# Pre-norm transformer block: linear attention, top-2 routed experts and a shared expert

A Trainium2 kernel in raw Bass, and a series of changes to it. Each change is traced through the code, then its result is given.

The kernel takes 4096 tokens in eight quads of 512 through a software-pipelined loop that normalizes them, applies linear attention, adds the residual, normalizes again and chooses two of 16 experts per token. GpSimd scatters each token's rows into per-expert regions of the DRAM tensor `routed`, and five turns of 16 blocks then load 128 rows each, run the expert's layers and scatter the scaled outputs into `results`. The shared expert runs beside this in 16 halves of 256 tokens: the tensor engine fills `pSG` and `pSU`, the scalar engine applies `Silu`, and the vector engine multiplies and later adds `pSD` into `X1`. Some halves run before the block loop, one in each later turn, and the rest after it. Each engine has its own program, and explicit semaphores alone order the engines and the transfers.

## The inputs

The reference program's inputs, by name, type and shape:

~~~text
L0_attn_x: float32 [16, 256, 128]
L0_attn_wq: float32 [128, 128]
L0_attn_wk: float32 [128, 128]
L0_attn_wv: float32 [128, 128]
L0_attn_wo: float32 [128, 128]
L0_attn_bo: float32 [128]
L0_ffn_router_w: float32 [16, 128]
L0_ffn_gate_up_w: float32 [16, 128, 256]
L0_ffn_down_w: float32 [16, 128, 128]
L0_ffn_shared_gate_w: float32 [256, 128]
L0_ffn_shared_up_w: float32 [256, 128]
L0_ffn_shared_down_w: float32 [128, 256]
~~~

## The kernel

This version passes the check below. Parts that the changes do not touch are left out, as marked.

~~~python
import concourse.bass as bass
from concourse import mybir
from contextlib import ExitStack
P = 128
D = 128
HEADS = 16
HD = D // HEADS
BATCHES, SEQ = 16, 256
TOKENS = BATCHES * SEQ
EXPERTS, TOP_K = 16, 2
EXP_DIM = 128
SHARED = 256
LN_EPS, ATT_EPS = 1e-5, 1e-6
QUAD = 4
QTOK = QUAD * P
NQ = TOKENS // QTOK
SPQ = QTOK // SEQ
RK = D + HEADS
REGION = TOKENS + P
REGION_BLOCKS = REGION // P
ROW = D + 2
SKIP = 1 << 20
PAIRS = TOP_K * TOKENS
MAX_BLOCKS = PAIRS // P + EXPERTS - 1
BODY = 16
TURNS = -(-MAX_BLOCKS // BODY)
BLOCKS = TURNS * BODY
HALF = 2 * P
HALVES = TOKENS // HALF
AHEAD = 5
AFTER = AHEAD + TURNS - 1
ACT_PADS = 6
LATER = 2
LEAD = 4
C_IDENT, C_TRI, C_MASK = 0, P, 2 * P
C_IOTA = C_MASK + RK
C_BASE = C_IOTA + EXPERTS
C_SLOT = C_BASE + EXPERTS
C_CUM = C_SLOT + 1
C_ALL = C_CUM + 2 * EXPERTS
W_Q, W_KV, W_O, W_R = 0, D, 3 * D, 4 * D
W_ALL = 4 * D + EXPERTS
F_EXP = 2 * EXP_DIM + D
F_SG = EXPERTS * F_EXP
F_SU = F_SG + SHARED
F_SD = F_SU + SHARED
F_ALL = F_SD + SHARED // P * D
def preln_block(nc, x, w_att, bo, w_ffn, consts, tokid, out):
    F32, BF16 = mybir.dt.float32, mybir.dt.bfloat16
    U32, I32 = mybir.dt.uint32, mybir.dt.int32
    ALU, ACT, AX = mybir.AluOpType, mybir.ActivationFunctionType, mybir.AxisListType
    x_v = x.rearrange("(q b p j) c -> q p b (j c)", b=SPQ, p=P, j=2)
    out_v = out.rearrange("(q b p j) c -> q p b (j c)", b=SPQ, p=P, j=2)
    with ExitStack() as ctx:
        def sb(name, shape, dt=F32):
            return ctx.enter_context(nc.sbuf_tensor(name, shape, dt))
        def pb(name, shape):
            return ctx.enter_context(nc.psum_tensor(name, shape, F32))
        def sem(name):
            return ctx.enter_context(nc.semaphore(name))
        routed = nc.dram_tensor("routed", ((EXPERTS + 1) * REGION, ROW), F32, kind="Internal").ap()
        results = nc.dram_tensor("results", (PAIRS, D), F32, kind="Internal").ap()
        res_v = results.rearrange("(k q b p j) c -> k q p b (j c)", k=TOP_K, b=SPQ, p=P, j=2)
        X = sb("X", [P, NQ * QTOK])
        X1 = sb("X1", [P, NQ * QTOK])
        ZT = sb("ZT", [P, NQ * QTOK])
        WA = sb("WA", [P, W_ALL])
        WF = sb("WF", [P, F_ALL])
        CN = sb("CN", [P, C_ALL])
        TOK = sb("TOK", [P, NQ * QUAD * TOP_K], U32)
# ... lines 71 to 80 left out
        XN = sb("XN", [P, 2, QUAD, D])
        XNT = sb("XNT", [P, 2, QTOK])
# ... lines 83 to 86 left out
        QF = sb("QF", [P, 2, QTOK])
        KF = sb("KF", [P, 2, QUAD, D])
        V = sb("V", [P, 2, QUAD, D + 4])
        KV = sb("KV", [P, SPQ, RK])
# ... lines 91 to 97 left out
        Z = sb("Z", [P, 2, QUAD, TOP_K, ROW])
# ... lines 99 to 107 left out
        ROWS = sb("ROWS", [P, 2, QUAD, TOP_K], U32)
# ... lines 109 to 121 left out
        XS = sb("XS", [P, BODY, ROW])
        Y = sb("Y", [P, BODY, D])
        xhT = sb("xhT", [P, 2, 2, P])
        sg = sb("sg", [P, 2, EXP_DIM])
        h = sb("h", [P, 2, EXP_DIM])
        sh_s = sb("sh_s", [P, 2 * HALF])
        sh_h = sb("sh_h", [P, 2 * HALF])
        YL = sb("YL", [P, NQ, TOP_K, QTOK])
        ysum = sb("ysum", [P, 2, QTOK])
        pT = pb("pT", [P, 512])
        pQ = pb("pQ", [P, 512])
        pKVN = pb("pKVN", [P, QUAD, 256])
        pKV = pb("pKV", [P, 2, 256])
        pN = pb("pN", [P, QUAD, 256])
        pZ = pb("pZ", [P, 512])
# ... lines 137 to 165 left out
        c_slot, c_slotk, c_rows = sem("c_slot"), sem("c_slotk"), sem("c_rows")
        c_ge, c_g1, c_pay = sem("c_ge"), sem("c_g1"), sem("c_pay")
        scat = [sem("scat0"), sem("scat1")]
        t_cnt, t_nba, t_nbb, t_nb, t_cum = sem("t_cnt"), sem("t_nba"), sem("t_nbb"), sem("t_nb"), sem("t_cum")
        t_v, t_tab, t_row, t_table, t_pad, t_pads = (sem("t_v"), sem("t_tab"), sem("t_row"),
                                                     sem("t_table"), sem("t_pad"), sem("t_pads"))
        xs = [sem(f"xs{j}") for j in range(BODY)]
        ysc = [sem(f"ysc{j}") for j in range(BODY)]
        s_T, s_xhT, s_gu, s_silu, s_h = sem("s_T"), sem("s_xhT"), sem("s_gu"), sem("s_silu"), sem("s_h")
        s_D, s_y = sem("s_D"), sem("s_y")
        h_gu, h_silu, h_h, h_d, h_add = sem("h_gu"), sem("h_silu"), sem("h_h"), sem("h_d"), sem("h_add")
        yl = [sem(f"yl{q}") for q in range(NQ)]
        c_sum, c_out, s_out = sem("c_sum"), sem("c_out"), sem("s_out")
        def wait(eng, semaphore, count):
            if not isinstance(count, int) or count > 0:
                eng.wait_ge(semaphore, count)
        def quad(t, q):
            return t[:, bass.ds(q * QTOK, QTOK)]
        def steps(eng, step):
            for s in range(4):
                step(s, s % 2)
            with eng.Fori(0, 1) as it:
                for u in range(2):
                    step(it * 2 + (4 + u), (4 + u) % 2)
            for s in range(6, NQ + 3):
                step(s, s % 2)
        def unit(u):
            return range(u * QUAD, (u + 1) * QUAD) if u < 2 else range((2 * u - 2) * QUAD, 2 * u * QUAD)
        def final(s):
            return isinstance(s, int) and s == NQ + 1
        def stats(s):
            return isinstance(s, int) and 0 < 2 * s < NQ
        def wait_apart(eng, semaphore, count):
            eng.wait_ge(semaphore, count)
            eng.sem_inc(waited, 1)
        def has(s, lag):
            return not isinstance(s, int) or 0 <= s - lag < NQ
        def values(eng, row, start, count, most):
            return nc.values_load_multi_w_load_instructions(
                row[0:1, bass.ds(start, count)], engines=(eng.engine,), min_val=0, max_val=most,
                skip_runtime_bounds_check_because="the table is clamped where it is made")[1]
        def pads(eng, first, count):
            for at in values(eng, pad_at, first, count, EXPERTS * REGION - P):
                eng.dma_start(routed[bass.ds(at, P), :], pad[:, :]).then_inc(t_pads, 16)
        block = ctx.enter_context(nc.Block())
        @block.sync
        def _(sp):
            sp.dma_start(quad(X, 0).rearrange("p (b f) -> p b f", b=SPQ), x_v[0]).then_inc(s_x, 16)
            sp.dma_start(bo_row[0:1, :], bo).then_inc(s_bo, 16)
            sp.wait_ge(s_x, 16)
            with sp.Fori(1, NQ) as q:
                sp.dma_start(quad(X, q).rearrange("p (b f) -> p b f", b=SPQ),
                             x_v[bass.ds(q, 1)].rearrange("o p b f -> (o p) b f")).then_inc(s_x, 16)
                wait_apart(sp, s_x, q * 16 + 16)
            sp.dma_start(WF[:, :], w_ffn).then_inc(s_wf, 16)
            sp.wait_ge(t_pad, 2)
            pads(sp, 0, EXPERTS - ACT_PADS)
            sp.dma_start(routed[EXPERTS * REGION:EXPERTS * REGION + P, :], pad[:, :]).then_inc(t_pads, 16)
            sp.wait_ge(t_pads, 16 * (EXPERTS + 1))
            for s_ in scat:
                sp.wait_ge(s_, 16 * QUAD * TOP_K * NQ // 2)
            sp.wait_ge(t_table, 2)
            def load(it):
                at = values(sp, table_b, it * BODY + LEAD, BODY, EXPERTS * REGION_BLOCKS)
                for j in range(BODY):
                    wait(sp, ysc[j], it * 16)
                    sp.dma_start(XS[:, j, :], routed[bass.ds(at[j] * P, P), :]).then_inc(xs[j], 16)
            load(0)
            with sp.Fori(1, TURNS) as it:
                load(it)
            for s_ in ysc:
                sp.wait_ge(s_, 16 * TURNS)
            for q in range(NQ):
                for k in range(TOP_K):
                    sp.dma_start(YL[:, q, k, :].rearrange("p (b f) -> p b f", b=SPQ), res_v[k, q]).then_inc(yl[q], 16)
            with sp.Fori(0, NQ) as q:
                wait_apart(sp, c_out, q + 1)
                sp.dma_start(out_v[bass.ds(q, 1)].rearrange("o p b f -> (o p) b f"),
                             quad(X1, q).rearrange("p (b f) -> p b f", b=SPQ)).then_inc(s_out, 16)
            sp.wait_ge(s_out, 16 * NQ)
        @block.gpsimd
        def _(pool):
            pool.wait_ge(s_bo_all, 2)
            bo_q = bo_all[:, :].unsqueeze(1).to_broadcast([P, QUAD, D])
            with pool.Fori(0, NQ) as q:
                pool.wait_ge(s_x, q * 16 + 16)
                nc.gpsimd.tensor_tensor(quad(X1, q).rearrange("p (t c) -> p t c", t=QUAD),
                                        quad(X, q).rearrange("p (t c) -> p t c", t=QUAD),
                                        bo_q, ALU.add).then_inc(s_xb, 1)
            def dispatch(q, par):
                pool.wait_ge(c_rows, q + 1)
                pool.wait_ge(c_pay, q + 1)
                wait_apart(pool, c_zdup, q + 1)
                for t in range(QUAD):
                    for k in range(TOP_K):
                        nc.gpsimd.indirect_dma_start(
                            routed, bass.IndirectOffsetOnAxis(ap=ROWS[:, par, t, k:k + 1], axis=0),
                            Z[:, par, t, k, :], None).then_inc(scat[par], 16)
            with pool.Fori(0, NQ // 2) as it:
                for par in range(2):
                    dispatch(it * 2 + par, par)
            with pool.Fori(0, TURNS) as it:
                for j in range(BODY):
                    if j % 2 == 0:
                        wait_apart(pool, s_y, it * BODY + (j + 2))
                    nc.gpsimd.indirect_dma_start(
                        results, bass.IndirectOffsetOnAxis(ap=XS[:, j, D:D + 1].bitcast(U32), axis=0),
                        Y[:, j, :], None, bounds_check=PAIRS - 1, oob_is_err=False).then_inc(ysc[j], 16)
            for q in range(NQ):
                pool.wait_ge(yl[q], 16 * TOP_K)
                if q >= 2:
                    pool.wait_ge(c_out, q - 1)
                nc.gpsimd.tensor_tensor(ysum[:, q % 2, :], YL[:, q, 0, :], YL[:, q, 1, :], ALU.add).then_inc(c_sum, 1)
        @block.scalar
        def _(act):
            act.dma_start(CN[:, :], consts).then_inc(s_cn, 16)
            act.dma_start(WA[:, :], w_att).then_inc(s_wa, 16)
            act.dma_start(TOK[:, :], tokid).then_inc(s_tok, 16)
            def rstd(mv, rs, aggr, ln, y, q, tiles=range(QUAD)):
                t = slice(tiles.start, tiles.stop)
                act.wait_ge(aggr, q + 1)
                nc.scalar.activation(rs[:, 0, t], mv[:, t, 1], ACT.Ln, bias=eps[:, 0:1]).then_inc(ln, 1)
                act.wait_ge(ln, q + 1)
                nc.scalar.activation(rs[:, 1, t], rs[:, 0, t], ACT.Exp, scale=-0.5).then_inc(y, 1)
            act.preload_act_table_set("natural_log_exp_and_others")
            rstd(a_mv, a_rs, a_aggr, a_ln, a_y, 0, unit(0))
            def norm1(q, par):
                if isinstance(q, int):
                    act.wait_ge(a_shift, q + 1 if q < 2 else q // 2 + 2)
                wait(act, a_T, q - 1)
                for t in range(QUAD):
                    i = nc.scalar.activation(XN[:, par, t, :], X[:, bass.ds(q * QTOK + t * D, D)], ACT.Identity,
                                             bias=a_rs[:, 5, bass.ds(q * QUAD + t, 1)],
                                             scale=a_rs[:, 4, bass.ds(q * QUAD + t, 1)])
                i.then_inc(a_norm, 1)
            norm1(0, 0)
            rstd(a_mv, a_rs, a_aggr, a_ln, a_y, 1, unit(1))
            def tokens_t(q, par):
                act.wait_ge(a_T, q + 1)
                wait(act, a_kv, q - 1)
                nc.scalar.copy(XNT[:, par, :], pT[:, :]).then_inc(a_xT, 1)
            tokens_t(0, 0)
            norm1(1, 1)
            def step(s, par):
# ... lines 310 to 349 left out
                if last:
                    q = s - 2
                    act.wait_ge(c_zT, q + 1)
                    nc.scalar.copy(quad(ZT, q), zT[:, :]).then_inc(c_zT2, 1)
            steps(act, step)
            def silu(n, j):
                act.wait_ge(s_gu, n + 1)
                wait(act, s_h, n - 1)
                nc.scalar.activation(sg[:, j % 2, :], pGU[j % 2][:, 0:EXP_DIM], ACT.Silu).then_inc(s_silu, 1)
            def scaled(n, j):
                act.wait_ge(s_D, n + 1)
                nc.scalar.activation(Y[:, j, :], pY, ACT.Copy, scale=XS[:, j, D + 1:D + 2]).then_inc(s_y, 1)
            def shared(i, pair=0):
                act.wait_ge(h_gu, i + 1)
                wait(act, h_h, i)
                nc.scalar.activation(sh_s[:, :], pSG[pair][:, :], ACT.Silu).then_inc(h_silu, 1)
            shared(0)
            act.wait_ge(t_pad, 2)
            for i in range(1, AHEAD):
                if i <= ACT_PADS // 2:
                    pads(act, EXPERTS - ACT_PADS + 2 * (i - 1), 2)
                shared(i, i % 2)
            def body(it, first):
                for j in range(BODY):
                    n = it * BODY + j
                    if not first and j == 5:
                        shared(it + (AHEAD - 1))
                    if not (first and j < 1):
                        silu(n - 1, (j - 1) % BODY)
                    if not (first and j < 4):
                        scaled(n - 4, (j - 4) % BODY)
            body(0, True)
            with act.Fori(1, TURNS) as it:
                body(it, False)
            silu(BLOCKS - 1, BODY - 1)
# ... lines 385 to 389 left out
        def _(dve):
# ... lines 391 to 398 left out
            nc.vector.memset(pad[:, D:D + 1].bitcast(U32), SKIP).then_inc(s_ones, 1)
            def bn_stats(src, at, stat, stats, tiles=range(QUAD)):
                for t in tiles:
                    i = nc.vector.bn_stats(stat[:, t, :], src[:, bass.ds(at + t * D, D)])
                i.then_inc(stats, 1)
            def bn_aggr(stat, mv, stats, aggr, q, tiles=range(QUAD)):
                wait_apart(dve, stats, q + 1)
                for t in tiles:
                    i = nc.vector.bn_aggr(mv[:, t, :], stat[:, t, :])
                i.then_inc(aggr, 1)
            def newton1(mv, rs, y, n1, q, tiles=range(QUAD)):
                t = slice(tiles.start, tiles.stop)
                dve.wait_ge(y, q + 1)
                nc.vector.scalar_tensor_tensor(rs[:, 2, t], mv[:, t, 1], LN_EPS, rs[:, 1, t], ALU.add, ALU.mult).then_inc(n1, 1)
            def newton2(rs, n1, n2, q, tiles=range(QUAD)):
                t = slice(tiles.start, tiles.stop)
                dve.wait_ge(n1, q + 1)
                nc.vector.scalar_tensor_tensor(rs[:, 3, t], rs[:, 2, t], -0.5, rs[:, 1, t], ALU.mult, ALU.mult).then_inc(n2, 1)
            def newton3(rs, n2, rstd, q, tiles=range(QUAD)):
                t = slice(tiles.start, tiles.stop)
                dve.wait_ge(n2, q + 1)
                nc.vector.scalar_tensor_tensor(rs[:, 4, t], rs[:, 3, t], 1.5, rs[:, 1, t], ALU.add, ALU.mult).then_inc(rstd, 1)
            def shift1(u):
                t = slice(unit(u).start, unit(u).stop)
                dve.wait_ge(a_rstd, u + 1)
                nc.vector.scalar_tensor_tensor(a_rs[:, 5, t], a_mv[:, t, 0], -1.0, a_rs[:, 4, t], ALU.mult, ALU.mult).then_inc(a_shift, 1)
            def residual(q):
                dve.wait_ge(b_wo, q + 1)
                dve.wait_ge(s_xb, q + 1)
                nc.vector.tensor_tensor(quad(X1, q), pO, quad(X1, q), ALU.add).then_inc(c_x1, 1)
            def norm2(q, par, turn):
                dve.wait_ge(c_rstd, q + 1)
                wait(dve, scat[par], turn)
                for t in range(QUAD):
                    i = nc.vector.tensor_scalar(Z[:, par, t, 0, 0:D], X1[:, bass.ds(q * QTOK + t * D, D)],
                                                c_mv[:, t, 0:1], c_rs[:, 4, t:t + 1], ALU.subtract, ALU.mult)
                i.then_inc(c_z, 1)
            def mask(q):
                dve.wait_ge(b_kv, q + 1)
                wait(dve, b_num, q)
                nc.vector.tensor_tensor(
                    KV[:, :, 0:D], pKV[:, :, 0:D],
                    CN[:, C_MASK:C_MASK + D].unsqueeze(1).to_broadcast([P, SPQ, D]), ALU.mult).then_inc(b_mask1, 1)
                nc.vector.tensor_tensor(
                    KV[:, :, D:RK], pKV[:, :, D:D + 1].to_broadcast([P, SPQ, HEADS]),
                    CN[:, C_MASK + D:C_MASK + RK].unsqueeze(1).to_broadcast([P, SPQ, HEADS]),
                    ALU.mult).then_inc(b_mask, 1)
            def attend1(q):
                dve.wait_ge(b_num, q + 1)
                nc.vector.tensor_scalar(den[:, :, :], pN[:, :, D:RK], ATT_EPS, None, ALU.add).then_inc(b_den, 1)
                dve.wait_ge(b_den, q + 1)
                nc.vector.reciprocal(rden[:, :, :], den[:, :, :]).then_inc(b_rden, 1)
            def attend2(q):
                dve.wait_ge(b_rden, q + 1)
                wait(dve, b_T, q)
                nc.vector.tensor_tensor(
                    att[:, :, :].rearrange("p t (h d) -> p t h d", d=HD),
                    pN[:, :, 0:D].rearrange("p t (h d) -> p t h d", d=HD),
                    rden[:, :, :].unsqueeze(3).to_broadcast([P, QUAD, HEADS, HD]), ALU.mult).then_inc(b_att, 1)
            def features_q(q, par):
                dve.wait_ge(a_eq, q + 1)
                wait(dve, b_num, q - 1)
                nc.vector.scalar_tensor_tensor(QF[:, par, :], pQ[:, :], 1.0, eq[:, :], ALU.add, ALU.max).then_inc(a_qf, 1)
            def features_k(q, par):
                dve.wait_ge(a_ek, q + 1)
                wait(dve, b_kv, q - 1)
                nc.vector.scalar_tensor_tensor(KF[:, par, :, :], pKVN[:, :, 0:D], 1.0, ek[:, :, :],
                                               ALU.add, ALU.max).then_inc(a_kf, 1)
            def route(q, par):
                wait_apart(dve, c_lg, q + 1)
# ... lines 469 to 477 left out
                dve.wait_ge(c_ge, q + 1)
                nc.vector.tensor_scalar(gate_1[:, :, :], gate_e[:, :, :], 1.0, None, ALU.add).then_inc(c_g1, 1)
                dve.wait_ge(c_idx, q + 1)
                nc.vector.tensor_tensor(
# ... lines 482 to 487 left out
                dve.wait_ge(c_oh, q + 1)
                nc.vector.tensor_tensor(chosen[:, :, :], onehot[:, :, 0, :], onehot[:, :, 1, :], ALU.add).then_inc(c_ch, 1)
                dve.wait_ge(c_ch, q + 1)
                with nc.allow_low_precision("counts up to 32 are exact in bfloat16"):
                    nc.vector.tensor_reduce(chosen_q[:, :], chosen[:, :, :].rearrange("p t e -> p e t"), AX.X, ALU.add).then_inc(c_chq, 1)
            def rows1(q):
                dve.wait_ge(c_rank, q + 1)
                nc.vector.tensor_tensor(
                    slot[:, :, :], pR,
                    CN[:, C_BASE:C_BASE + EXPERTS].unsqueeze(1).to_broadcast([P, QUAD, EXPERTS]), ALU.add).then_inc(c_slot, 1)
                dve.wait_ge(c_chq, q + 1)
                nc.vector.tensor_tensor(chosen_all[:, :], chosen_all[:, :], chosen_q[:, :], ALU.add).then_inc(c_cha, 1)
            def rows2(q):
                dve.wait_ge(c_slot, q + 1)
                nc.vector.tensor_tensor(slot_k[:, :, :, :], onehot[:, :, :, :],
                                        slot[:, :, :].unsqueeze(2).to_broadcast([P, QUAD, TOP_K, EXPERTS]),
                                        ALU.mult).then_inc(c_slotk, 1)
            def rows3(q, par):
                dve.wait_ge(c_slotk, q + 1)
                with nc.allow_low_precision("row numbers are whole and below 2 ** 24"):
                    nc.vector.tensor_reduce(ROWS[:, par, :, :], slot_k[:, :, :, :], AX.X, ALU.add).then_inc(c_rows, 1)
            def step(s, par):
                this, att_, last, tail, coming = has(s, 0), has(s, 1), has(s, 2), has(s, 3), has(s, -1)
                if last:
                    residual(s - 2)
                    wait_apart(dve, c_x1, s - 1)
                    bn_stats(X1, (s - 2) * QTOK, c_stat, c_stats)
                    bn_aggr(c_stat, c_mv, c_stats, c_aggr, s - 2)
# ... lines 516 to 555 left out
            def dve_turn(s, par):
                q = s - 2
                return (q - 1) * 64 if par == 1 else q * 64
            def statistics(u):
                wait_apart(dve, s_x, unit(u).stop // QUAD * 16)
                bn_stats(X, 0, a_stat, a_stats, unit(u))
                bn_aggr(a_stat, a_mv, a_stats, a_aggr, u, unit(u))
# ... lines 563 to 575 left out
            steps(dve, step)
            def transposed(n, j, rows=True, hid=True):
                a, b = (0 if rows else 1), (2 if hid else 1)
                dve.wait_ge(s_T, n + 1)
                wait(dve, s_D, n - 4)
                nc.vector.tensor_copy(xhT[:, j % 2, a:b, :], pXH[:, a:b, :]).then_inc(s_xhT, 1)
            def hidden(n, j):
                dve.wait_ge(s_silu, n + 1)
                nc.vector.tensor_tensor(h[:, j % 2, :], pGU[j % 2][:, EXP_DIM:2 * EXP_DIM], sg[:, j % 2, :],
                                        ALU.mult).then_inc(s_h, 1)
            def shared_h(i, pair=0):
                dve.wait_ge(h_silu, i + 1)
                wait(dve, h_d, i)
                nc.vector.tensor_tensor(sh_h[:, :], pSU[pair], sh_s[:, :], ALU.mult).then_inc(h_h, 1)
            def shared_add(i):
                dve.wait_ge(h_d, i + 1)
                x1 = X1[:, bass.ds(i * HALF, HALF)]
                nc.vector.tensor_tensor(x1, pSD, x1, ALU.add).then_inc(h_add, 1)
            dve.wait_ge(t_cnt, 1)
            cnt = pZ[0:EXPERTS, 0:P]
            nc.vector.tensor_scalar(nb_a[:, :], cnt, float(P - 1), None, ALU.add).then_inc(t_nba, 1)
            nc.vector.tensor_tensor(pad_at[0:1, :], pZ[0:1, 256:256 + EXPERTS], CN[0:1, C_BASE:C_BASE + EXPERTS],
                                    ALU.add).then_inc(t_pad, 1)
            dve.wait_ge(t_nba, 1)
            nc.vector.tensor_single_scalar(nb_b[:, :], nb_a[:, :], 7, ALU.arith_shift_right).then_inc(t_nbb, 1)
# ... lines 601 to 606 left out
            slot_id = CN[:, C_SLOT:C_SLOT + 1]
            nc.vector.tensor_scalar(before[:, :], cum, slot_id, None, ALU.is_le).then_inc(t_v, 1)
            dve.wait_ge(t_v, 1)
            nc.vector.tensor_tensor(before_nb[:, :], before[:, :], nbs, ALU.mult).then_inc(t_v, 1)
            nc.vector.tensor_reduce(blk[:, 0:1], before[:, :], AX.X, ALU.add).then_inc(t_v, 1)
            dve.wait_ge(t_v, 3)
            nc.vector.tensor_reduce(blk[:, 1:2], before_nb[:, :], AX.X, ALU.add).then_inc(t_v, 1)
            nc.vector.tensor_scalar(blk[:, 2:3], blk[:, 0:1], float(REGION_BLOCKS), slot_id, ALU.mult, ALU.add).then_inc(t_v, 1)
            nc.vector.tensor_scalar(table_f[:, 1:2], blk[:, 0:1], float(EXPERTS - 1), float(F_EXP), ALU.min, ALU.mult)
            dve.wait_ge(t_v, 5)
            nc.vector.tensor_scalar(table_f[:, 0:1], blk[:, 2:3], blk[:, 1:2], float(EXPERTS * REGION_BLOCKS),
                                    ALU.subtract, ALU.min).then_inc(t_tab, 1)
            shared_h(1, 1)
            shared_add(0)
            dve.wait_ge(t_row, 1)
            nc.vector.tensor_copy(table_b[0:1, LEAD:], pZ[0:1, P:2 * P])
            nc.vector.tensor_copy(table_e[0:1, LEAD:], pZ[0:1, 2 * P:3 * P]).then_inc(t_table, 1)
            for i in range(1, AHEAD):
                if i + 1 < AHEAD:
                    shared_h(i + 1, (i + 1) % 2)
                if i + 1 < AHEAD:
                    shared_add(i)
            def body(it, first):
                for j in range(BODY):
                    n = it * BODY + j
                    if not first and j == 6:
                        shared_h(it + (AHEAD - 1))
                    if j == (3 if first else 9):
                        shared_add(it + (AHEAD - 1))
                    transposed(n, j, hid=not (first and j < 3))
                    if not (first and j < 2):
                        hidden(n - 2, (j - 2) % BODY)
            body(0, True)
            with dve.Fori(1, TURNS) as it:
                body(it, False)
            for k in range(3):
                transposed(BLOCKS + k, k, rows=False)
                if k < 2:
                    hidden(BLOCKS - 2 + k, BODY - 2 + k)
            def total(q, par):
                dve.wait_ge(c_sum, q + 1)
                nc.vector.tensor_tensor(quad(X1, q), quad(X1, q), ysum[:, par, :], ALU.add).then_inc(c_out, 1)
            for i in range(AFTER, HALVES):
                shared_h(i, i % 2)
                if i > AFTER:
                    shared_add(i - 1)
                if i - AFTER >= LATER:
                    total(i - AFTER - LATER, (i - AFTER - LATER) % 2)
            shared_add(HALVES - 1)
            dve.wait_ge(h_add, HALVES)
            for q in range(HALVES - AFTER - LATER, NQ):
                total(q, q % 2)
        @block.tensor
        def _(pe):
            pe.wait_ge(s_ones, 2)
            pe.wait_ge(s_bo, 16)
            pe.wait_ge(s_cn, 16)
            pe.wait_ge(s_wa, 16)
            def shared_gu_part(i, part, pair=0):
                f, w0, bank = part // 2, (F_SG, F_SU)[part % 2], (pSG, pSU)[part % 2][pair]
                if part == 0:
                    wait(pe, h_h, i - 1 if isinstance(i, int) else i)
                l = nc.tensor.matmul(bank[:, f * HALF:(f + 1) * HALF], WF[:, w0 + f * P:w0 + (f + 1) * P],
                                     ZT[:, bass.ds(i * HALF, HALF)], start=True, stop=True)
                if part == 3:
                    l.then_inc(h_gu, 1)
            def shared_d_part(i, t):
                if t == 0:
                    pe.wait_ge(h_h, i + 1)
                    wait(pe, h_add, i)
                for f in range(2):
                    l = nc.tensor.matmul(pSD[:, t * D:(t + 1) * D],
                                         sh_h[:, f * HALF + t * P:f * HALF + (t + 1) * P],
                                         WF[:, F_SD + f * D:F_SD + (f + 1) * D], start=(f == 0), stop=(f == 1))
                if t == 1:
                    l.then_inc(h_d, 1)
            def shared_gu(i):
                for part in range(4):
                    shared_gu_part(i, part, i % 2)
            def shared_d(i):
                for t in range(2):
                    shared_d_part(i, t)
            def tokens_t(q, par):
                pe.wait_ge(a_norm, q + 1)
                wait(pe, a_xT, q)
                for t in range(QUAD):
                    i = nc.tensor.transpose(pT[:, t * P:(t + 1) * P], XN[:, par, t, :], ident)
                i.then_inc(a_T, 1)
            def step(s, par):
# ... lines 696 to 706 left out
                if has(s, 0):
                    pe.wait_ge(a_xT, s + 1)
                    wait(pe, a_qf, s)
                    nc.tensor.matmul(pQ[:, :], WA[:, W_Q:W_Q + D], XNT[:, par, :], start=True, stop=True).then_inc(a_q, 1)
                if has(s, 3):
                    q = s - 3
# ... lines 713 to 719 left out
                    nc.tensor.matmul(pR, ones[:, :], chosen_all[:, :].unsqueeze(1).to_broadcast([P, QUAD, EXPERTS]),
                                     start=False, stop=True).then_inc(c_rank, 1)
                if has(s, 1):
                    q = s - 1
                    pe.wait_ge(a_qf, q + 1)
                    pe.wait_ge(b_mask, q + 1)
                    wait(pe, b_att, q)
                    wait(pe, c_x1, q)
                    for t in range(QUAD):
                        i = nc.tensor.matmul(pN[:, t, 0:RK], QF[:, par1, t * P:(t + 1) * P], KV[:, t // 2, :],
                                             start=True, stop=True)
                    i.then_inc(b_num, 1)
                if has(s, 0):
                    wait(pe, a_kf, s)
                    wait(pe, a_v, s)
                    for t in range(QUAD):
                        i = nc.tensor.matmul(pKVN[:, t, :], XNT[:, par, t * P:(t + 1) * P], WA[:, W_KV:W_KV + 2 * D],
                                             start=True, stop=True)
                    i.then_inc(a_kv, 1)
                if final(s):
                    pe.wait_ge(c_x1, NQ)
                    pe.wait_ge(s_wf, 16)
                    pe.wait_ge(c_zT2, 1)
                    shared_gu(0)
                if has(s, 2):
                    q = s - 2
                    pe.wait_ge(c_z, q + 1)
                    wait(pe, c_slot, q)
                    for t in range(QUAD):
                        i = nc.tensor.transpose(pZ[:, t * P:(t + 1) * P], Z[:, par, t, 0, 0:D], ident)
                    i.then_inc(c_T, 1)
                if has(s, 1):
# ... lines 752 to 756 left out
                if has(s, 2):
                    q = s - 2
                    pe.wait_ge(c_zT, q + 1)
                    for t in range(QUAD):
                        i = nc.tensor.matmul(pL[:, t, :], zT[:, t * P:(t + 1) * P], WA[:, W_R:W_R + EXPERTS],
                                             start=True, stop=True)
                    i.then_inc(c_lg, 1)
                if final(s):
                    shared_gu(1)
                if has(s, 1):
                    q = s - 1
                    pe.wait_ge(b_aT, q + 1)
                    for t in range(QUAD):
                        i = nc.tensor.matmul(pO[:, t * P:(t + 1) * P], attT[:, t * P:(t + 1) * P], WA[:, W_O:W_O + D],
                                             start=True, stop=True)
                    i.then_inc(b_wo, 1)
                if has(s, -1):
                    tokens_t(s + 1, par1)
            nc.tensor.matmul(pQ[:, 0:D], ones_row[0:1, :], bo_row[0:1, :], start=True, stop=True).then_inc(s_bo_all, 1)
            tokens_t(0, 0)
            pe.wait_ge(s_tri, 1)
            pe.wait_ge(s_bo_all, 2)
            steps(pe, step)
            def transposes(n, it, j, rows=True, hid=True):
                if rows:
                    pe.wait_ge(xs[j], it * 16 + 16)
                wait(pe, s_xhT, n)
                if rows:
                    i = nc.tensor.transpose(pXH[:, 0, :], XS[:, j, 0:D], ident)
                if hid:
                    pe.wait_ge(s_h, n - 2)
                    i = nc.tensor.transpose(pXH[:, 1, :], h[:, (j - 3) % 2, :], ident)
                i.then_inc(s_T, 1)
            def gate_up(n, j, w):
                nc.tensor.matmul(pGU[j % 2][:, 0:2 * EXP_DIM], xhT[:, j % 2, 0, :],
                                 WF[:, bass.ds(w, 2 * EXP_DIM)], start=True, stop=True).then_inc(s_gu, 1)
            def down(n, j, w):
                wait(pe, s_y, n)
                nc.tensor.matmul(pY, xhT[:, (j + 3) % 2, 1, :], WF[:, bass.ds(w + 2 * EXP_DIM, D)],
                                 start=True, stop=True).then_inc(s_D, 1)
            def body(it, first):
                w = values(pe, table_e, it * BODY, BODY + LEAD, (EXPERTS - 1) * F_EXP)
                for j in range(BODY):
                    n = it * BODY + j
                    if not first and 1 <= j <= 4:
                        shared_gu_part(it + (AHEAD - 1), j - 1)
                    if (1 <= j <= 2) if first else (7 <= j <= 8):
                        shared_d_part(it + (AHEAD - 1), j - (1 if first else 7))
                    transposes(n, it, j, hid=not (first and j < 3))
                    if not (first and j < 1):
                        gate_up(n - 1, (j - 1) % BODY, w[j - 1 + LEAD])
                    if not (first and j < 4):
                        down(n - 4, (j - 4) % BODY, w[j - 4 + LEAD])
            pe.wait_ge(c_cha, NQ)
            pe.wait_ge(c_slot, NQ)
            nc.tensor.matmul(pZ[0:EXPERTS, 0:P], chosen_all[:, :], ones[:, :], start=True, stop=True)
            nc.tensor.matmul(pZ[0:1, 256:256 + EXPERTS], ones[:, 0:1], chosen_all[:, :], start=True, stop=True).then_inc(t_cnt, 1)
            pe.wait_ge(c_zT2, NQ)
            pe.wait_ge(t_nb, 1)
            pe.wait_ge(t_pad, 2)
            nc.tensor.matmul(pZ[:, 0:2 * EXPERTS], nb[:, :], CN[0:EXPERTS, C_CUM:C_CUM + 2 * EXPERTS],
                             start=True, stop=True).then_inc(t_cum, 1)
            shared_d(0)
            shared_gu(2)
            pe.wait_ge(t_tab, 1)
            for a in range(2):
                i = nc.tensor.matmul(pZ[0:1, 128 + a * P:128 + (a + 1) * P], table_f[:, a:a + 1], ident, start=True, stop=True)
            i.then_inc(t_row, 1)
            for i in range(1, AHEAD - 1):
                shared_d(i)
                if i + 2 < AHEAD:
                    shared_gu(i + 2)
            pe.wait_ge(t_table, 2)
            body(0, True)
            with pe.Fori(1, TURNS) as it:
                body(it, False)
            w = values(pe, table_e, BLOCKS, LEAD, (EXPERTS - 1) * F_EXP)
            for k in range(4):
                if k < 3:
                    transposes(BLOCKS + k, 0, k, rows=False)
                else:
                    pe.wait_ge(s_xhT, BLOCKS + k)
                if k == 0:
                    gate_up(BLOCKS - 1, BODY - 1, w[LEAD - 1])
                down(BLOCKS - 4 + k, BODY - 4 + k, w[LEAD - 4 + k])
            pe.wait_ge(h_h, AFTER)
            shared_gu(AFTER)
            shared_gu(AFTER + 1)
            for i in range(AFTER, HALVES):
                shared_d(i)
                if i + 2 < HALVES:
                    shared_gu(i + 2)
def kernel(L0_attn_x, L0_attn_wq, L0_attn_wk, L0_attn_wv, L0_attn_wo, L0_attn_bo, L0_ffn_router_w,
           L0_ffn_gate_up_w, L0_ffn_down_w, L0_ffn_shared_gate_w, L0_ffn_shared_up_w, L0_ffn_shared_down_w):
    import numpy as np
    import concourse.bacc as bacc
    from concourse.bass_utils import run_bass_kernel_spmd
    f32 = np.float32
# ... lines 855 to 885 left out
    args = [nc.dram_tensor(n, a.shape, mybir.dt.from_np(a.dtype), kind="ExternalInput").ap() for n, a in arrays.items()]
    out = nc.dram_tensor("out", (TOKENS, D), mybir.dt.float32, kind="ExternalOutput").ap()
# ... lines 888 to 891 left out
~~~

## The check

Each version is built for the chip and then run in the instruction-level simulator with its race detector on. The run must end, and the outputs must be finite and agree with the reference within bounds. A version can fail by a data race (a PSUM bank conflict among them), a semaphore race, a deadlock, NaN or inf, wrong values, a read of memory that it has not written, or a refusal by the build. The simulator fills memory that was never written with NaN and refuses most reads of bytes that still belong to an earlier tile.

## Change 1, to the kernel above

~~~diff
--- before.py
+++ after.py
@@ -30,7 +30,6 @@
 AHEAD = 5
 AFTER = AHEAD + TURNS - 1
 ACT_PADS = 6
-LATER = 2
 LEAD = 4
 C_IDENT, C_TRI, C_MASK = 0, P, 2 * P
 C_IOTA = C_MASK + RK
@@ -127,7 +126,7 @@
         sh_s = sb("sh_s", [P, 2 * HALF])
         sh_h = sb("sh_h", [P, 2 * HALF])
         YL = sb("YL", [P, NQ, TOP_K, QTOK])
-        ysum = sb("ysum", [P, 2, QTOK])
+        ysum = YL[:, :, 0, :]
         pT = pb("pT", [P, 512])
         pQ = pb("pQ", [P, 512])
         pKVN = pb("pKVN", [P, QUAD, 256])
@@ -169,8 +168,8 @@
         t_cnt, t_nba, t_nbb, t_nb, t_cum = sem("t_cnt"), sem("t_nba"), sem("t_nbb"), sem("t_nb"), sem("t_cum")
         t_v, t_tab, t_row, t_table, t_pad, t_pads = (sem("t_v"), sem("t_tab"), sem("t_row"),
                                                      sem("t_table"), sem("t_pad"), sem("t_pads"))
-        xs = [sem(f"xs{j}") for j in range(BODY)]
-        ysc = [sem(f"ysc{j}") for j in range(BODY)]
+        xs = [sem(f"xs{j}") for j in range(BODY // 2)]
+        ysc = [sem(f"ysc{j}") for j in range(BODY // 2)]
         s_T, s_xhT, s_gu, s_silu, s_h = sem("s_T"), sem("s_xhT"), sem("s_gu"), sem("s_silu"), sem("s_h")
         s_D, s_y = sem("s_D"), sem("s_y")
         h_gu, h_silu, h_h, h_d, h_add = sem("h_gu"), sem("h_silu"), sem("h_h"), sem("h_d"), sem("h_add")
@@ -228,13 +227,14 @@
             def load(it):
                 at = values(sp, table_b, it * BODY + LEAD, BODY, EXPERTS * REGION_BLOCKS)
                 for j in range(BODY):
-                    wait(sp, ysc[j], it * 16)
-                    sp.dma_start(XS[:, j, :], routed[bass.ds(at[j] * P, P), :]).then_inc(xs[j], 16)
+                    if j % 2 == 0:
+                        wait(sp, ysc[j // 2], it * 32)
+                    sp.dma_start(XS[:, j, :], routed[bass.ds(at[j] * P, P), :]).then_inc(xs[j // 2], 16)
             load(0)
             with sp.Fori(1, TURNS) as it:
                 load(it)
             for s_ in ysc:
-                sp.wait_ge(s_, 16 * TURNS)
+                sp.wait_ge(s_, 32 * TURNS)
             for q in range(NQ):
                 for k in range(TOP_K):
                     sp.dma_start(YL[:, q, k, :].rearrange("p (b f) -> p b f", b=SPQ), res_v[k, q]).then_inc(yl[q], 16)
@@ -270,12 +270,10 @@
                         wait_apart(pool, s_y, it * BODY + (j + 2))
                     nc.gpsimd.indirect_dma_start(
                         results, bass.IndirectOffsetOnAxis(ap=XS[:, j, D:D + 1].bitcast(U32), axis=0),
-                        Y[:, j, :], None, bounds_check=PAIRS - 1, oob_is_err=False).then_inc(ysc[j], 16)
+                        Y[:, j, :], None, bounds_check=PAIRS - 1, oob_is_err=False).then_inc(ysc[j // 2], 16)
             for q in range(NQ):
                 pool.wait_ge(yl[q], 16 * TOP_K)
-                if q >= 2:
-                    pool.wait_ge(c_out, q - 1)
-                nc.gpsimd.tensor_tensor(ysum[:, q % 2, :], YL[:, q, 0, :], YL[:, q, 1, :], ALU.add).then_inc(c_sum, 1)
+                nc.gpsimd.tensor_tensor(ysum[:, q, :], YL[:, q, 0, :], YL[:, q, 1, :], ALU.add).then_inc(c_sum, 1)
         @block.scalar
         def _(act):
             act.dma_start(CN[:, :], consts).then_inc(s_cn, 16)
@@ -643,19 +641,22 @@
                 transposed(BLOCKS + k, k, rows=False)
                 if k < 2:
                     hidden(BLOCKS - 2 + k, BODY - 2 + k)
-            def total(q, par):
+            def total(q):
                 dve.wait_ge(c_sum, q + 1)
-                nc.vector.tensor_tensor(quad(X1, q), quad(X1, q), ysum[:, par, :], ALU.add).then_inc(c_out, 1)
+                dve.wait_ge(h_add, 2 * q + 2)
+                nc.vector.tensor_tensor(quad(X1, q), quad(X1, q), ysum[:, q, :], ALU.add).then_inc(c_out, 1)
+            def due(k):
+                return max(0, k - 1) + max(0, k - 4)
             for i in range(AFTER, HALVES):
                 shared_h(i, i % 2)
                 if i > AFTER:
                     shared_add(i - 1)
-                if i - AFTER >= LATER:
-                    total(i - AFTER - LATER, (i - AFTER - LATER) % 2)
+                k = i - AFTER
+                for q in range(due(k - 1), due(k)):
+                    total(q)
             shared_add(HALVES - 1)
-            dve.wait_ge(h_add, HALVES)
-            for q in range(HALVES - AFTER - LATER, NQ):
-                total(q, q % 2)
+            for q in range(due(HALVES - 1 - AFTER), NQ):
+                total(q)
         @block.tensor
         def _(pe):
             pe.wait_ge(s_ones, 2)
@@ -778,8 +779,8 @@
             pe.wait_ge(s_bo_all, 2)
             steps(pe, step)
             def transposes(n, it, j, rows=True, hid=True):
-                if rows:
-                    pe.wait_ge(xs[j], it * 16 + 16)
+                if rows and j % 2 == 0:
+                    pe.wait_ge(xs[j // 2], it * 32 + 32)
                 wait(pe, s_xhT, n)
                 if rows:
                     i = nc.tensor.transpose(pXH[:, 0, :], XS[:, j, 0:D], ident)
~~~

The change lets two blocks share each `xs` and `ysc` semaphore, keeps `ysum` in the `k` = 0 half of `YL`, and calls `total` by `due` with an `h_add` wait. Two things are to be checked: whether every awaited `xs` or `ysc` count implies that both blocks' transfers have landed, and whether the `shared_add` calls ahead of each `total(q)` bring `h_add` to `2 * q + 2`.

`load(it)` adds 16 to `xs[j // 2]` for each of two blocks, 32 per turn, and the tensor engine awaits `it * 32 + 32` at even `j`, ahead of both transposes. The Trainium skill's page "DMA: Bandwidth & Descriptors" warns that a later transfer can fill a shared count early. Here each awaited count is all that has been issued: the pair is reloaded only after `wait(sp, ysc[j // 2], it * 32)`, and its scatters also add 32 per turn. The final `32 * TURNS`, 160, is likewise the full total.

`ysum[:, q, :]` is `YL[:, q, 0, :]`, so GpSimd's add overwrites its own first input element for element after `yl[q]` reaches 32. No slot is reused.

`due(k)` is 0, 0, 1, 2, 3, 5, 7 for `k` from 0 to 6, so the loop takes `q` 0 to 6 once and the tail takes 7. At step `k`, `shared_add` has been called for halves 0 to `8 + k`, giving `9 + k` increments. At `k` = 6, `total(6)` needs 14 and 15 are issued; `total(7)` needs 16 and follows `shared_add(15)`.

Verdict: it passes the check.

Result: the version passed the check.

## Change 2, to the kernel above

~~~diff
--- before.py
+++ after.py
@@ -27,7 +27,7 @@
 BLOCKS = TURNS * BODY
 HALF = 2 * P
 HALVES = TOKENS // HALF
-AHEAD = 5
+AHEAD = 6
 AFTER = AHEAD + TURNS - 1
 ACT_PADS = 6
 LATER = 2
@@ -624,14 +624,13 @@
             for i in range(1, AHEAD):
                 if i + 1 < AHEAD:
                     shared_h(i + 1, (i + 1) % 2)
-                if i + 1 < AHEAD:
-                    shared_add(i)
+                shared_add(i)
             def body(it, first):
                 for j in range(BODY):
                     n = it * BODY + j
                     if not first and j == 6:
                         shared_h(it + (AHEAD - 1))
-                    if j == (3 if first else 9):
+                    if not first and j == 9:
                         shared_add(it + (AHEAD - 1))
                     transposed(n, j, hid=not (first and j < 3))
                     if not (first and j < 2):
@@ -800,8 +799,8 @@
                     n = it * BODY + j
                     if not first and 1 <= j <= 4:
                         shared_gu_part(it + (AHEAD - 1), j - 1)
-                    if (1 <= j <= 2) if first else (7 <= j <= 8):
-                        shared_d_part(it + (AHEAD - 1), j - (1 if first else 7))
+                    if not first and 7 <= j <= 8:
+                        shared_d_part(it + (AHEAD - 1), j - 7)
                     transposes(n, it, j, hid=not (first and j < 3))
                     if not (first and j < 1):
                         gate_up(n - 1, (j - 1) % BODY, w[j - 1 + LEAD])
@@ -822,7 +821,7 @@
             for a in range(2):
                 i = nc.tensor.matmul(pZ[0:1, 128 + a * P:128 + (a + 1) * P], table_f[:, a:a + 1], ident, start=True, stop=True)
             i.then_inc(t_row, 1)
-            for i in range(1, AHEAD - 1):
+            for i in range(1, AHEAD):
                 shared_d(i)
                 if i + 2 < AHEAD:
                     shared_gu(i + 2)
~~~

The change raises `AHEAD` to 6 and finishes all halves below `AHEAD` before the block loop, so the first turn carries no shared work. Two things are to be checked: whether all engines take each half exactly once and in the same order, and whether the reads of `pSG[1]` and `pSU[1]` for half 5 end before `body` can reuse any of their banks.

`AHEAD = 6` makes `AFTER` 10. The tensor engine's prologue now ends with `shared_gu(5)`, `shared_d(4)` and `shared_d(5)`. The vector loop calls `shared_h(2)` to `shared_h(5)` and `shared_add(1)` to `shared_add(5)`; the scalar loop calls `shared(1)` to `shared(5)`. All three skip turn 0 and take half `it + 5`, 6 to 9, in turns 1 to 4. The tensor and vector loops from `AFTER` take 10 to 15, so 6 + 4 + 6 halves run in ascending order.

`shared(5, 1)` reads `pSG[1]` and raises `h_silu` to 6. `shared_h(5, 1)` awaits that, reads `pSU[1]` and raises `h_h` to 6. `shared_d_part(5, 0)` awaits 6 ahead of `body(0, True)`. By the Trainium skill's page "PSUM — Partial Sum Buffer", an increment attached to an engine instruction fires on completion, so both reads have ended before `body`.

In turn 1, `shared_gu_part` awaits `h_h` 6, past half 4's use of pair 0, and `shared_d_part` awaits `h_add` 6 before rewriting `pSD`. `pe.wait_ge(h_h, AFTER)` clears half 9 before half 10 reuses pair 0.

Verdict: it passes the check.

Result: the version passed the check.

## Change 3, on top of change 1

~~~diff
--- before.py
+++ after.py
@@ -234,7 +234,7 @@
             with sp.Fori(1, TURNS) as it:
                 load(it)
             for s_ in ysc:
-                sp.wait_ge(s_, 32 * TURNS)
+                sp.wait_ge(s_, 16 * TURNS)
             for q in range(NQ):
                 for k in range(TOP_K):
                     sp.dma_start(YL[:, q, k, :].rearrange("p (b f) -> p b f", b=SPQ), res_v[k, q]).then_inc(yl[q], 16)
~~~

The change lowers the count that the sync engine awaits on each `ysc` semaphore before the `YL` loads from `32 * TURNS` to `16 * TURNS`. Two things are to be checked: whether that wait holds the reads of `res_v` until every scatter into `results` has landed, and whether the `ysc` waits in `load` keep each `XS` slot intact until its scatter has read it.

Each turn issues two scatters on every `ysc[j // 2]`, 16 apiece, so five turns bring each semaphore to 160. The lowered wait asks for `16 * TURNS`, which is 80. `load(4)` has already awaited `it * 32`, 128, on all eight semaphores, so the sync engine passes the new wait at once. The last row loads of turn 4 have only just been issued, and each of its scatters stands behind `s_y`, which follows the matmuls on those rows.

The `YL` loads therefore read `res_v` with nothing holding them behind the scatters of blocks 64 to 79, of which the later ones are still outstanding. The 8192 pairs fit 64 blocks only when all 16 expert counts are multiples of 128; uneven counts put pairs into later blocks, and those scatters are the writers of their rows of `results`. The loads fetch rows not yet written, which the simulator holds as NaN.

In `load`, `wait(sp, ysc[j // 2], it * 32)` stands before both reloads of a pair and equals every increment issued by then. Each `XS` slot stays intact until its scatter has read it, so only the reads of `results` go wrong.

Verdict: it produces NaN or inf.

Result: the version produced NaN or inf.

~~~text
NonfiniteError: results has 3456 nan elements, 5.2734375%
~~~

## Change 4, on top of change 2

~~~diff
--- before.py
+++ after.py
@@ -27,10 +27,10 @@
 BLOCKS = TURNS * BODY
 HALF = 2 * P
 HALVES = TOKENS // HALF
-AHEAD = 6
+AHEAD = 5
 AFTER = AHEAD + TURNS - 1
 ACT_PADS = 6
-LATER = 2
+LATER = 3
 LEAD = 4
 C_IDENT, C_TRI, C_MASK = 0, P, 2 * P
 C_IOTA = C_MASK + RK
~~~

The change sets `AHEAD` to 5 and `LATER` to 3, leaving the code around them as it is. Two things are to be checked: whether the prologue, the turns and the loop from `AFTER` together take every half once with the same bank pair on all engines, and whether the loop and the tail call `total` once for each `q`, in the order of `c_sum`.

`AHEAD = 5` makes `AFTER` 9. The tensor engine's prologue takes `shared_gu` and `shared_d` through half 4, the vector loop calls `shared_h(2)` to `shared_h(4)` and `shared_add(1)` to `shared_add(4)`, and the scalar loop calls `shared(1)` to `shared(4)`, every bank pair being the half's number modulo 2. Turns 1 to 4 take half `it + 4`, 5 to 8, in pair 0. From `AFTER` the tensor and vector loops take 9 to 15, so 5 + 4 + 7 is 16. Half 5 follows half 4 into pair 0; its index is a loop register, so `shared_gu_part` awaits `h_h` 5, past half 4's reads. `pe.wait_ge(h_h, AFTER)` clears half 8 before half 10 takes pair 0.

With `LATER = 3` the loop calls `total` at `i` = 12 to 15 for `q` 0 to 3, and `range(4, 8)` gives the rest. Each awaits `c_sum` `q + 1` and reads slot `q % 2`, which GpSimd refills only after `c_out` `q + 1`.

At `i` = `12 + q`, `shared_add(i - 1)` awaits an `h_d` whose `shared_d_part` awaited `h_add` `i - 1`, so halves 0 to `10 + q` are added. The tail awaits 16.

Verdict: it passes the check.

Result: the version passed the check.
